# A change to a kernel

A Trainium2 kernel in raw Bass. Each change is traced through the code before it is run; then its result is given, and at the end why.

## The inputs

From the reference program:

~~~python
kernel_name = 'mk_early_fusion_d1_tok_img1024_r4_a6e3a4'
~~~

The reference program's inputs, by name, type and shape:

~~~text
x: float32 [32, 3, 96, 96]
txt: float32 [32, 77, 256]
L0_tok_W: float32 [256, 768]
L0_tok_b: float32 [256]
L0_tok_cls_token: float32 [1, 1, 256]
L0_tok_pos_enc: float32 [1, 37, 256]
L0_attn_Wq: float32 [256, 1024]
L0_attn_Wk: float32 [256, 1024]
L0_attn_Wv: float32 [256, 1024]
L0_attn_Wo: float32 [1024, 256]
L0_ffn_router_w: float32 [256, 8]
L0_ffn_router_b: float32 [8]
L0_ffn_w1: float32 [8, 256, 1024]
L0_ffn_b1: float32 [8, 1024]
L0_ffn_w2: float32 [8, 1024, 256]
L0_ffn_b2: float32 [8, 256]
~~~

## The kernel

This version passes the check below. Parts that the changes do not touch are left out, as marked.

~~~python
from contextlib import ExitStack
import concourse.bass as bass
from concourse import mybir
F32 = mybir.dt.float32
F32R = mybir.dt.float32r
BF16 = mybir.dt.bfloat16
I32 = mybir.dt.int32
ALU = mybir.AluOpType
ACT = mybir.ActivationFunctionType
AX = mybir.AxisListType
B, CH, IMG = 32, 3, 96
PX = 16
NPS = IMG // PX
NP = NPS * NPS
TXT = 77
T = 1 + NP + TXT
D = 256
H, DK = 16, 64
HD = H * DK
E, HID = 8, 1024
TOPK = 2
CAP = -(-B * T * 5 // (4 * E))
EPS = 1e-5
SCALE = DK ** -0.5
NEG = -3.0e38
OUT_OF_RANGE = 16384.0
GB = 4
G = B // GB
GT = GB * T
KC = D // 128
HP = H // 2
PAIRS = HP * GB // 2
PR = CH * PX
HPX = PX // 2
ROW = 272
GATE0, ID = D, D + E
CT = CAP // T
MC = HID // 128
SPLIT_N = (288, CAP - 288)
FIRST_TILES = SPLIT_N[0] // T
SLOT_PARTS = ((0, 3), (3, CT - 3))
XJOBS = [(k, part) for part in SLOT_PARTS for k in range(KC)]
EB = 8
AHEAD = 2
ROUTE_PARTS = (2, 5, 5, 6, 5, 5)
ROUTE_STEPS = sum(ROUTE_PARTS)
CONSTS, SMALL = 9, 64
PIX_ROWS = 16 * CH * GB // 2
TOKENS = 16 * 4
assert CAP == CT * T and GT <= 512 and IMG == NPS * PX
def build(nc, x, txt, tokW, tok_b, cls_token, pos_enc, Wq, Wk, Wv, Wo,
          router_w, router_b, w1, b1, w2, b2, out, slots):
    ctx = ExitStack()
    with ctx:
        def sem(name):
            return ctx.enter_context(nc.semaphore(name))
        base_addr = -(-nc.sbuf_base // 32) * 32
        used = [base_addr]
        def place(name, shape, dt=F32):
            size = 2 if dt == BF16 else 4
            for n in shape[1:]:
                size *= n
            t = nc.alloc_sbuf_tensor_at(name, shape, dt, offset=used[0])
            used[0] += -(-size // 32) * 32
            return t
# ... lines 66 to 72 left out
        mask = place("mask", [T, T])
# ... lines 74 to 89 left out
        xn = place("xn", [T, GB, D])
        hx = place("hx", [T, GB, D])
        h2 = place("h2", [T, GB, D])
        xT_hi = place("xT_hi", [128, KC, GT], F32R)
        xT_lo = place("xT_lo", [128, KC, GT], F32R)
        qT = place("qT", [128, 2, GT])
        kT = place("kT", [128, 2, GB, 2, T])
        vv = place("vv", [T, GB, HD])
        sm = place("sm", [T, 2, 4, T])
        pr = place("pr", [T, 4, 4, T])
        pT = place("pT", [T, 2, 4, T])
        oT_at = used[0]
        oT_hi = place("oT_hi", [128, HP, GT], F32R)
        oT_lo = place("oT_lo", [128, HP, GT], F32R)
        oT_end = used[0]
        x2T = nc.alloc_sbuf_tensor_at("x2T", [128, KC, GT], F32, offset=x2T_at)
        rows = place("rows", [T, GB, ROW])
        mx = place("mx", [T, 2, 4])
# ... lines 108 to 131 left out
        before = place("before", [T, GB + 1, E], BF16)
# ... lines 133 to 163 left out
        def psum(name):
            return ctx.enter_context(nc.psum_tensor(name, [128, 512], F32))
        bank = [psum(f"bank{i}") for i in range(3)]
        score_bank = [psum(f"score_bank{i}") for i in range(2)]
        pT_bank = psum("pT_bank")
        o_bank = [psum(f"o_bank{i}") for i in range(2)]
        ident_zero, ident_done = sem("ident_zero"), sem("ident_done")
        mask_zero, consts_done = sem("mask_zero"), sem("consts_done")
        fill_done, base_zero, key_pad = sem("fill_done"), sem("base_zero"), sem("key_pad")
        tokW_in, b1_in, small_in = sem("tokW_in"), sem("b1_in"), sem("small_in")
        stage_a_in, stage_b_in = sem("stage_a_in"), sem("stage_b_in")
        stage_a_hi, stage_b_hi = sem("stage_a_hi"), sem("stage_b_hi")
        stage_a_lo, stage_b_lo = sem("stage_a_lo"), sem("stage_b_lo")
        rows_in = [sem(f"rows_in{i}") for i in range(2)]
        pix_in, tokens_in = sem("pix_in"), sem("tokens_in")
        embedded, embT_done, packed = sem("embedded"), sem("embT_done"), sem("packed")
        slots_cleared, out_set = sem("slots_cleared"), sem("out_set")
        filled = sem("filled")
        act_drained, dve_drained = sem("act_drained"), sem("dve_drained")
        scores_done, max_done, bias_done = sem("scores_done"), sem("max_done"), sem("bias_done")
        exp_done, recip_done, normed = sem("exp_done"), sem("recip_done"), sem("normed")
        pT_done, pT_copied = sem("pT_done"), sem("pT_copied")
        o_done, o_hi, o_lo = sem("o_done"), sem("o_hi"), sem("o_lo")
        based, first_based, hx_done = sem("based"), sem("first_based"), sem("hx_done")
        stats1, moments1, vareps1, rstd1_done, xn_done = (sem(n) for n in ("stats1", "moments1", "vareps1", "rstd1_done", "xn_done"))
        stats2, moments2, vareps2, rstd2_done, xn2_done = (sem(n) for n in ("stats2", "moments2", "vareps2", "rstd2_done", "xn2_done"))
        routed, lexp_done = sem("routed"), sem("lexp_done")
        dispatched = sem("dispatched")
        waits_passed = sem("waits_passed")
        b2_in, meta_done = sem("b2_in"), sem("meta_done")
        slots_in = [sem(f"slots_in{i}") for i in range(2)]
        w1_hi_done, w1_lo_done, w2_hi_done, w2_lo_done = (sem(n) for n in ("w1_hi_done", "w1_lo_done", "w2_hi_done", "w2_lo_done"))
        w1_in, w2_in = sem("w1_in"), sem("w2_in")
        e_filled, gelu_done, hid_hi_done, hid_done = (sem(n) for n in ("e_filled", "gelu_done", "hid_hi_done", "hid_done"))
        xs_hi, xs_done, y_done, gated, added = (sem(n) for n in ("xs_hi", "xs_done", "y_done", "gated", "added"))
        block = ctx.enter_context(nc.Block())
        START = ([("W", "a")] * 4 + [("B", "d"), ("E", "d")] + [("X", "ad")] * 2
                 + [("V", "a"), ("V", "d")] * GB + [("Q", "d"), ("K", "ad"), ("Q", "d")])
        AT_E, AT_Y, AT_L, AT_X = 1, 8, 12, 13
        V_FIRST = {AT_X + 1: (0,), AT_X + 2: (1, 2), AT_X + 3: (3,)}
        V_SECOND = {PAIRS + 1: (0, 1), PAIRS + 2: (2, 3)}
        STATS2, MOMENTS2, NORM2 = {1: (0, 1), 2: (2, 3)}, 3, {5: (0, 1), 6: (2, 3)}
        STATS1, MOMENTS1, NORM1 = {7: (0, 1), 8: (2, 3)}, 8, {10: (0, 1), 11: (2, 3)}
        AT_PACK = 10
        AT_BASE, AT_RSTD1, AT_RSTD2 = 5, 9, 4
        WO_AT, WO_PARTS = 4, 4
        ROUTE_AT = {AT_L + 3: 1, PAIRS: 2, PAIRS + 1: 3, PAIRS + 2: 4}
        LAST_QK = PAIRS - 3
        def next_qk(n):
            return "KQ"[n % 2], n // 2 + 1 + n % 2
        def body_jobs(first, last):
            jobs = []
            for n in range(PAIRS + 3):
                if n < LAST_QK:
                    jobs.append(next_qk(n) + (("ad", "d")[n % 2],))
                if not last and n == AT_E:
                    jobs.append(("E", 0, "d"))
                if not first and n == AT_Y:
                    jobs += [("Y", 0, "a"), ("Y", 1, "d")]
                if not first and n == AT_L:
                    jobs.append(("L", 0, "d"))
                if not last and n == AT_X:
                    jobs += [("X", 0, "ad"), ("X", 1, "ad")]
                if not last:
                    jobs += [("V", 2 * b, "a") for b in V_FIRST.get(n, ())]
                    jobs += [("V", 2 * b + 1, "d") for b in V_SECOND.get(n, ())]
            if not first:
                jobs.append(("C", 0, "d"))
            jobs += [("O", 0, "d"), ("O", 1, "d")]
            if not last:
                jobs += [("Q", 0, "d"), ("K", 0, "ad"), ("Q", 1, "d")]
            return jobs
        START_JOBS = []
        seen = {}
        for name, by in START:
            START_JOBS.append((name, seen.get(name, 0), by))
            seen[name] = seen.get(name, 0) + 1
        END_JOBS = [("Y", 0, "a"), ("Y", 1, "d"), ("L", 0, "d"), ("C", 0, "d")]
        FIRST, STEADY, LAST = body_jobs(True, False), body_jobs(False, False), body_jobs(False, True)
        def count(jobs, engine=None):
            return sum(1 for j in jobs if engine is None or engine in j[2])
        def before_body(g, engine=None):
            n = count(START_JOBS, engine)
            if isinstance(g, int) and g == 0:
                return n
            n += count(FIRST, engine)
            k = count(STEADY, engine)
            return (g * k) + (n - k)
        def sequence(g):
            if isinstance(g, int) and g == 0:
                return START_JOBS + FIRST, len(START_JOBS)
            own = LAST if isinstance(g, int) and g == G - 1 else STEADY
            prev = START_JOBS + FIRST + STEADY
            return prev + own, len(prev)
        class Jobs:
            def __init__(self, where):
                if isinstance(where, str) and where == "start":
                    self.seq, self.at, self.g = START_JOBS, 0, None
                elif isinstance(where, str):
                    self.seq = START_JOBS + FIRST + STEADY * (G - 2) + LAST + END_JOBS
                    self.at, self.g = len(self.seq) - len(END_JOBS), None
                else:
                    self.seq, self.at = sequence(where)
                    self.g = where
            def index(self, name, k):
                for i in range(self.at, len(self.seq)):
                    if self.seq[i][:2] == (name, k):
                        return i
                raise KeyError((name, k))
            def bank(self, name, k):
                return bank[self.index(name, k) % len(bank)]
            def total(self, i, engine=None):
                own = count(self.seq[self.at:i + 1], engine) if i >= self.at else -count(self.seq[i + 1:self.at], engine)
                if self.g is None:
                    return count(self.seq[:i + 1], engine)
                return before_body(self.g, engine) + own
            def last_before(self, name, k):
                return max(i for i in range(self.at) if self.seq[i][:2] == (name, k))
            def filled(self, name, k):
                return self.total(self.index(name, k))
            def emptied(self, i):
                sems = {"a": act_drained, "d": dve_drained}
                return [(sems[e], self.total(i, e)) for e in self.seq[i][2]]
            def drained(self, name, k):
                return self.emptied(self.index(name, k))
            def bank_free(self, name, k):
                i = self.index(name, k) - len(bank)
                return self.emptied(i) if i >= 0 else []
        NF, NX = 2 * MC, len(XJOBS)
        ebanks = bank + score_bank + [pT_bank] + o_bank
        EXPERT_JOBS = [("S", 0, i) for i in range(NX)]
# ... lines 295 to 299 left out
        def ebank(name, e, k):
            return ebanks[EXPERT_JOBS.index((name, e, k)) % EB]
        def e_count(name, e, k):
            return EXPERT_JOBS.index((name, e, k)) + 1
        def ebank_free(name, e, k):
            i = EXPERT_JOBS.index((name, e, k)) - EB
            if i < 0:
                return []
            was, f, n = EXPERT_JOBS[i]
            return [{"H": (gelu_done, NF * f + n + 1), "S": (xs_done, NX * f + n + 1), "Y": (y_done, CT * f + n + 1)}[was]]
        def pair(g, n):
            return g * PAIRS + n
        def wait_all(eng, waits):
            for s, v in waits:
                eng.wait_ge(s, v)
        def halves(out_ap, a, b, start, stop, pe):
            pe.matmul(out_ap, a[0], b[0], start=start, stop=False)
            pe.matmul(out_ap, a[0], b[1], start=False, stop=False)
            return pe.matmul(out_ap, a[1], b[0], start=False, stop=stop)
        def wait_apart(eng, *waits):
            for s, v in waits:
                eng.wait_ge(s, v)
            if not all(isinstance(v, int) for _, v in waits):
                eng.sem_inc(waits_passed, 1)
        def attention_over(eng):
            eng.wait_ge(dispatched, 16 * TOPK * B)
            eng.wait_ge(out_set, 16 * G)
        @block.sync
        def _(sp):
            def load_pixels(g):
                for b in range(GB):
                    for c in range(CH):
                        src = x[bass.ds(GB * g + b, 1), c].rearrange("b (n r) w -> r (b n) w", r=PX)
                        sp.dma_start(pix[2 * PX * c:2 * PX * (c + 1):2, b, :, :], src).then_inc(rows_in[b // 2], 16)
                flat = pix[:, :, :, :].rearrange("p b n w -> p (b n w)")
                half = GB // 2 * NPS * IMG
                for i in range(2):
                    sp.wait_ge(rows_in[i], PIX_ROWS * (g + 1))
                    end = (i + 1) * half - HPX
                    start = 0 if i == 0 else half - HPX
                    sp.dma_start(flat[1:2 * PR:2, start:end], flat[0:2 * PR:2, start + HPX:end + HPX]).then_inc(pix_in, 16)
            def load_text(g):
                sp.dma_start(hraw[1 + NP:T, :, :], txt[bass.ts(g, GB)].rearrange("b t d -> t b d")).then_inc(tokens_in, 16)
                sp.dma_start(hraw[0:1, :, :], cls_token.broadcast_to([1, GB, D])).then_inc(tokens_in, 16)
            def place_patches():
                for q in range(2):
                    sp.dma_start(hraw[1:1 + NP, q:GB:2, :], emb[q * NP:(q + 1) * NP, :, :]).then_inc(tokens_in, 16)
            def set_out(g):
                sp.dma_start(out[bass.ts(g, GT), :].rearrange("(b t) d -> t b d", t=T), h2[:, :, :]).then_inc(out_set, 16)
            sp.dma_start(tok_raw[:, :, :], tokW.rearrange("(c p) f -> p c f", p=128)).then_inc(tokW_in, 16)
            load_pixels(0)
# ... lines 351 to 356 left out
            load_pixels(1)
            sp.wait_ge(fill_done, 2)
            for e in range(E):
                sp.dma_start(slots[e * CAP:(e + 1) * CAP, :].rearrange("(t p) r -> p t r", p=T), fill[:, :, :]).then_inc(slots_cleared, 16)
# ... lines 361 to 363 left out
            def body(g, first=False, last=False):
# ... lines 365 to 371 left out
                if not first:
                    wait_all(sp, jobs.emptied(jobs.last_before("O", 1)))
                    set_out(g - 1)
                if not last:
# ... lines 376 to 387 left out
            def load_w1(e):
                sp.dma_start(stage_a[:, :].rearrange("p (c n) -> p c n", c=KC), w1[bass.ds(e, 1)].rearrange("e (c p) n -> p (e c) n", p=128)).then_inc(w1_in, 16)
            def load_w2(e):
                sp.dma_start(stage_b[:, :].rearrange("p (c n) -> p c n", c=MC), w2[bass.ds(e, 1)].rearrange("e (c p) n -> p (e c) n", p=128)).then_inc(w2_in, 16)
            def load_slots(e):
                sp.dma_start(xs[e % 2][:, :, :], slots[e * CAP:(e + 1) * CAP, :].rearrange("(t p) r -> p t r", p=T)).then_inc(slots_in[e % 2], 16)
# ... lines 394 to 412 left out
        def _(pool):
            def after(*waits):
                wait_apart(pool, *waits)
            pool.memset(ident[:, :], 0.0).then_inc(ident_zero, 1)
            pool.wait_ge(ident_zero, 1)
            pool.affine_select(out=ident[:, :], in_=ident[:, :], compare_op=ALU.not_equal, fill=1.0, base=0,
                               pattern=[[-1, 128]], channel_multiplier=1).then_inc(ident_done, 1)
            pool.memset(fill[:, :, :], 0.0).then_inc(fill_done, 1)
            pool.memset(base[:, :], 0.0).then_inc(base_zero, 1)
            pool.memset(brow[:, :], 0.0).then_inc(base_zero, 1)
            pool.wait_ge(fill_done, 1)
            pool.iota(fill[:, :, ID:ID + 1], pattern=[[T, CT], [1, 1]], base=B * T, channel_multiplier=1,
                      allow_small_or_imprecise_dtypes=True).then_inc(fill_done, 1)
            pool.memset(mask[:, :], 0.0).then_inc(mask_zero, 1)
            pool.memset(upto[:, :], 1.0).then_inc(mask_zero, 1)
            pool.memset(ones[:, :], 1.0).then_inc(consts_done, 1)
# ... lines 429 to 436 left out
            pool.iota(io8[:, :, :], pattern=[[0, GB], [1, E]], base=-E, channel_multiplier=0,
                      allow_small_or_imprecise_dtypes=True).then_inc(consts_done, 1)
            pool.iota(tokid[:, :], pattern=[[T, GB]], base=0, channel_multiplier=1,
                      allow_small_or_imprecise_dtypes=True).then_inc(consts_done, 1)
            pool.wait_ge(small_in, SMALL)
            pool.tensor_tensor(base[0:1 + NP, :], base[0:1 + NP, :], brow[0:1 + NP, :], ALU.add).then_inc(consts_done, 1)
            def add_base(g, half):
                if half == 0:
                    after((tokens_in, TOKENS * (g + 1)), (consts_done, CONSTS))
                b = slice(2 * half, 2 * half + 2)
                pool.tensor_tensor(hraw[:, b, :], hraw[:, b, :], base[:, None, :].broadcast_to([T, 2, D]), ALU.add).then_inc(based, 1)
            def rstd(k, moments, vareps, done, mv, ve, out_t):
                after((moments, k + 1))
                pool.tensor_scalar(ve[:, :], mv[:, :, 1], EPS, 1.0, ALU.add, ALU.mult).then_inc(vareps, 1)
                after((vareps, k + 1))
                pool.tensor_tensor(out_t[:, :], ve[:, :], neg_half[:, :], ALU.pow).then_inc(done, 1)
            def dispatch(k, i):
                after((routed, ROUTE_STEPS * (k + 1)), (slots_cleared, 16 * (E + 1)))
                b, j = divmod(i, TOPK)
                pool.indirect_dma_start(slots, bass.IndirectOffsetOnAxis(ap=slot[:, j, b:b + 1], axis=0),
                                        rows[:, b, :], None, bounds_check=E * CAP - 1, oob_is_err=False).then_inc(dispatched, 16)
# ... lines 458 to 491 left out
            def add_results(e):
                for t in range(CT):
                    pool.wait_ge(gated, CT * e + t + 1)
                    pool.indirect_dma_start(out, bass.IndirectOffsetOnAxis(ap=dest[e % 2][:, t:t + 1], axis=0),
                                            yout[:, t, :], None, compute_op=ALU.add).then_inc(added, 16)
# ... lines 497 to 501 left out
        def _(act):
            act.dma_start(b1_raw[:, :], b1.rearrange("e (m p) -> (e m) p", p=128)).then_inc(b1_in, 16)
            def drain(jobs, name, k, dst, src, **kw):
                act.wait_ge(filled, jobs.filled(name, k))
                act.activation(dst, src, ACT.Copy, **kw).then_inc(act_drained, 1)
            def drain_x(jobs, k):
                drain(jobs, "X", k, xT_hi[:, k, :], jobs.bank("X", k)[:, 0:GT])
            def drain_k(jobs, c):
                drain(jobs, "K", c, kT[0:DK, c % 2, :, 0, :], jobs.bank("K", c)[0:DK, 0:GT].rearrange("p (b t) -> p b t", b=GB))
            def drain_v(jobs, b):
                drain(jobs, "V", 2 * b, vv[:, b, 0:512], jobs.bank("V", 2 * b)[0:T, :])
            def drain_y(jobs):
                drain(jobs, "Y", 0, x2T[:, 0, :], jobs.bank("Y", 0)[:, 0:GT])
            def pack(g):
                act.wait_ge(pix_in, 32 * (g + 1))
                if not (isinstance(g, int) and g == 0):
                    act.wait_ge(embedded, g)
                act.activation(tok[:, :, :], pix[:, :, :, :].rearrange("p b n w -> p (b n w)").rearrange("p (t j) -> p j t", j=PX)[:, 0:HPX, :],
                               ACT.Copy).then_inc(packed, 1)
# ... lines 521 to 525 left out
            act.dma_start(router_bb[:, :, :], router_b.rearrange("(o b e) -> o b e", o=1, b=1).broadcast_to([T, GB, E])).then_inc(small_in, 16)
            act.wait_ge(base_zero, 2)
            act.dma_start(base[0:1 + NP, :], pos_enc[0, :, :]).then_inc(small_in, 16)
            act.dma_start(brow[1:1 + NP, :], tok_b.rearrange("(o d) -> o d", o=1).broadcast_to([NP, D])).then_inc(small_in, 16)
# ... lines 530 to 537 left out
            act.activation(wqkv_hi[:, :, HD:2 * HD], stage_a[:, :].rearrange("p (c n) -> p c n", c=KC), ACT.Copy).then_inc(stage_a_hi, 1)
            for k in range(KC):
                drain_x(jobs, k)
            pack(1)
            for b in range(GB):
                drain_v(jobs, b)
            act.wait_ge(key_pad, 1)
            drain_k(jobs, 0)
            def router_exp(k):
                act.wait_ge(routed, ROUTE_STEPS * k + ROUTE_PARTS[0])
                act.activation(ex[:, :, :], ls[:, :, :], ACT.Exp).then_inc(lexp_done, 1)
            def body(g, first=False, last=False):
                jobs = Jobs(g)
                for n in range(PAIRS + 3):
                    if 1 <= n <= LAST_QK and n % 2 == 1:
                        drain_k(jobs, n // 2 + 1)
                    if not first and n == AT_Y + 1:
                        drain_y(jobs)
# ... lines 556 to 561 left out
                    if 3 <= n:
                        m = n - 3
                        c, b = m // 2, 2 * (m % 2)
                        if first and m == 0:
                            act.wait_ge(slots_cleared, 16 * (E + 1))
                        act.wait_ge(o_done, pair(g, m + 1))
                        act.activation(oT_hi[:, c, b * T:(b + 2) * T], o_bank[m % 2][:, 0:2 * T], ACT.Copy).then_inc(o_hi, 1)
                    if 2 <= n < PAIRS + 2:
                        m = n - 2
                        act.wait_ge(pT_done, pair(g, m + 1))
                        act.activation(pT[:, m % 2, :, :], pT_bank[0:T, 0:4 * T].rearrange("p (i q) -> p i q", i=4), ACT.Copy).then_inc(pT_copied, 1)
                    if n < PAIRS:
                        act.wait_ge(bias_done, pair(g, n + 1))
                        if not (first and n < 4):
                            act.wait_ge(pT_done, pair(g, n - 3))
                        for i in range(4):
                            a = act.activation(pr[:, n % 4, i, :], sm[:, n % 2, i, :], ACT.Exp, bias=nb[:, n % 2, i:i + 1],
# ... lines 579 to 598 left out
            def split_w1(e, k):
                if k == 0:
                    act.wait_ge(w1_in, 16 * (e + 1))
                c = slice(k % 2 * 512, k % 2 * 512 + 512)
                act.activation(w1_hi[:, k // 2, c], stage_a[:, :].rearrange("p (c n) -> p c n", c=KC)[:, k // 2, c], ACT.Copy).then_inc(w1_hi_done, 1)
            def split_w2(e, k):
                if k == 0:
                    act.wait_ge(w2_in, 16 * (e + 1))
                c = slice(2 * k, 2 * k + 2)
                act.activation(w2_hi[e % 2][:, c, :], stage_b[:, :].rearrange("p (c n) -> p c n", c=MC)[:, c, :], ACT.Copy).then_inc(w2_hi_done, 1)
            def drain_slots(e):
                for i, (k, (t0, nt)) in enumerate(XJOBS):
                    act.wait_ge(e_filled, e_count("S", e, i))
                    act.activation(xsT_hi[:, k, t0 * T:(t0 + nt) * T], ebank("S", e, i)[:, 0:nt * T], ACT.Copy).then_inc(xs_hi, 1)
            def first_layer(e):
                for j in range(NF):
                    i, m = divmod(j, MC)
                    if e == 0 and j in (1, 3, 5, 7):
                        split_w2(0, j // 2)
                    act.wait_ge(e_filled, e_count("H", e, j))
                    if NF * e + j >= 4:
                        act.wait_ge(hid_done, NF * e + j - 3)
                    act.activation(gl[:, j % 4, 0:SPLIT_N[i]], ebank("H", e, j)[:, 0:SPLIT_N[i]], ACT.Gelu,
                                   bias=b1T[:, MC * e + m:MC * e + m + 1]).then_inc(gelu_done, 1)
            def gate_results(e, t):
                act.wait_ge(y_done, CT * e + t + 1)
                if t == 0 and e > 0:
                    act.wait_ge(added, 16 * CT * e)
                act.activation(yout[:, t, :], ysum[:, t, :], ACT.Copy, scale=gate[e % 2][:, t:t + 1]).then_inc(gated, 1)
# ... lines 628 to 647 left out
        def _(dve):
            def split_low(lo, whole, hi, done):
                dve.tensor_tensor(lo, whole, hi.bitcast(F32), ALU.subtract).then_inc(done, 1)
            def drain(jobs, name, k, dst, src):
                dve.wait_ge(filled, jobs.filled(name, k))
                dve.tensor_copy(dst, src).then_inc(dve_drained, 1)
            def drain_x(jobs, k):
                dve.wait_ge(filled, jobs.filled("X", k))
                dve.wait_ge(act_drained, jobs.total(jobs.index("X", k), "a"))
                split_low(xT_lo[:, k, :], jobs.bank("X", k)[:, 0:GT], xT_hi[:, k, :], dve_drained)
            def drain_q(jobs, c):
                drain(jobs, "Q", c, qT[:, c % 2, :], jobs.bank("Q", c)[:, 0:GT])
            def drain_k(jobs, c):
                drain(jobs, "K", c, kT[DK:128, c % 2, :, 1, :], jobs.bank("K", c)[DK:128, 0:GT].rearrange("p (b t) -> p b t", b=GB))
            def drain_v(jobs, b):
                drain(jobs, "V", 2 * b + 1, vv[:, b, 512:1024], jobs.bank("V", 2 * b + 1)[0:T, :])
            def drain_o(jobs, g, k):
                dve.wait_ge(filled, jobs.filled("O", k))
                if not (isinstance(g, int) and g == 0):
                    dve.wait_ge(out_set, 16 * g)
                dve.tensor_tensor(h2[:, 2 * k:2 * k + 2, :], jobs.bank("O", k)[0:T, :].rearrange("p (b d) -> p b d", b=2),
                                  hx[:, 2 * k:2 * k + 2, :], ALU.add).then_inc(dve_drained, 1)
            def statistics(b, src, st, stats):
                dve.bn_stats(st[:, b, :], src[:, b, :]).then_inc(stats, 1)
            def moments(k, st, mv, stats, done):
                wait_apart(dve, (stats, GB * k + GB))
                for b in range(GB):
                    i = dve.bn_aggr(mv[:, b, :], st[:, b, :])
                i.then_inc(done, 1)
            def normalise(b, dst, src, mv, rstd, done):
                dve.tensor_scalar(dst, src, mv[:, b, 0:1], rstd[:, b:b + 1], ALU.subtract, ALU.mult).then_inc(done, 1)
            def drain_embedded(g):
                dve.wait_ge(embedded, g + 1)
                dve.tensor_copy(embT[:, :, :], score_bank[0][:, 0:KC * GB * NP].rearrange("p (k t) -> p k t", k=KC)).then_inc(embT_done, 1)
            def drain_e(jobs):
                drain(jobs, "E", 0, emb[:, :, :], jobs.bank("E", 0)[0:2 * NP, :].rearrange("p (k d) -> p k d", k=2))
            dve.memset(kT[:, :, :, :, :], 0.0).then_inc(key_pad, 1)
            jobs = Jobs("start")
            drain(jobs, "B", 0, b1T[:, :], jobs.bank("B", 0)[:, 0:E * MC])
            dve.wait_ge(stage_a_hi, 1)
            split_low(wqkv_lo[:, :, 2 * HD:], stage_a[:, :].rearrange("p (c n) -> p c n", c=KC), wqkv_hi[:, :, 2 * HD:], stage_a_lo)
            drain_embedded(0)
            drain_e(jobs)
# ... lines 691 to 707 left out
            dve.wait_ge(stage_a_hi, 2)
            split_low(wqkv_lo[:, :, HD:2 * HD], stage_a[:, :].rearrange("p (c n) -> p c n", c=KC), wqkv_hi[:, :, HD:2 * HD], stage_a_lo)
            for b in range(GB):
                drain_v(jobs, b)
            drain_embedded(1)
            drain_q(jobs, 0)
            dve.wait_ge(key_pad, 1)
            drain_k(jobs, 0)
            drain_q(jobs, 1)
            dve.wait_ge(consts_done, CONSTS)
            def over_experts(ap):
                return ap[:, :, None].broadcast_to([T, GB, E])
            def route(jobs, k, part):
                at = [ROUTE_STEPS * k + sum(ROUTE_PARTS[:part])]
                made = [0]
                def step(ins):
                    ins.then_inc(routed, 1)
                    made[0] += 1
                def latest():
                    dve.wait_ge(routed, at[0] + made[0])
# ... lines 728 to 783 left out
            def normalise_rows(k, b):
                dve.wait_ge(rstd2_done, k + 1)
                normalise(b, rows[:, b, 0:D], h2[:, b, :], mv2, rstd2, xn2_done)
            def body(g, first=False, last=False):
                jobs = Jobs(g)
                for n in range(PAIRS + 3):
                    if 1 <= n <= LAST_QK:
                        name, c = next_qk(n - 1)
                        (drain_k if name == "K" else drain_q)(jobs, c)
                    if not last and n == AT_E + 1:
                        drain_e(jobs)
                    if not first and n == AT_Y + 1:
                        drain(jobs, "Y", 1, x2T[:, 1, :], jobs.bank("Y", 1)[:, 0:GT])
                    if not first and n == AT_L + 1:
                        route(jobs, g - 1, 0)
                    if not last and n == AT_X:
                        for k in range(KC):
                            drain_x(jobs, k)
                    if n < PAIRS:
                        wait_apart(dve, (scores_done, pair(g, n + 1)))
                        for i in range(4):
                            m = dve.tensor_tensor_reduce(sm[:, n % 2, i, :], score_bank[n % 2][0:T, i * T:(i + 1) * T], mask[:, :],
                                                         1.0, NEG, ALU.add, ALU.max, mx[:, n % 2, i:i + 1])
                        m.then_inc(max_done, 1)
                        dve.wait_ge(max_done, pair(g, n + 1))
                        dve.tensor_scalar(nb[:, n % 2, :], mx[:, n % 2, :], -SCALE, None, ALU.mult).then_inc(bias_done, 1)
                    if 1 <= n <= PAIRS:
                        dve.wait_ge(exp_done, pair(g, n))
                        dve.reciprocal(rc[:, (n - 1) % 4, :], rs[:, (n - 1) % 4, :]).then_inc(recip_done, 1)
                    if 3 <= n:
                        m = n - 3
                        c, b = m // 2, 2 * (m % 2)
                        dve.wait_ge(o_hi, pair(g, m + 1))
                        split_low(oT_lo[:, c, b * T:(b + 2) * T], o_bank[m % 2][:, 0:2 * T], oT_hi[:, c, b * T:(b + 2) * T], o_lo)
                    if first and n - 1 - WO_AT in range(WO_PARTS):
# ... lines 819 to 830 left out
                    if not last:
# ... lines 832 to 842 left out
                        for b in V_SECOND.get(n, ()):
                            drain_v(jobs, b)
                if not last and not (isinstance(g, int) and g == G - 2):
                    drain_embedded(g + 2)
                if not first:
                    route(jobs, g - 1, 5)
                for k in range(2):
                    drain_o(jobs, g, k)
                    if last:
                        dve.wait_ge(dve_drained, jobs.total(jobs.index("O", k), "d"))
                        for b in (2 * k, 2 * k + 1):
                            statistics(b, h2, st2, stats2)
                if not last:
                    drain_q(jobs, 0)
                    drain_k(jobs, 0)
                    drain_q(jobs, 1)
                if not first:
                    wait_apart(dve, (dispatched, 16 * TOPK * GB * g))
            body(0, first=True)
            for g in range(1, G - 2):
                body(g)
            body(G - 2)
            body(G - 1, last=True)
            jobs = Jobs("end")
            moments(G - 1, st2, mv2, stats2, moments2)
# ... lines 868 to 872 left out
            def w1_low(e):
                for k in range(4):
                    c = slice(k % 2 * 512, k % 2 * 512 + 512)
                    dve.wait_ge(w1_hi_done, 4 * e + k + 1)
                    split_low(w1_lo[:, k // 2, c], stage_a[:, :].rearrange("p (c n) -> p c n", c=KC)[:, k // 2, c], w1_hi[:, k // 2, c], w1_lo_done)
            def w2_low(e, k):
                c = slice(2 * k, 2 * k + 2)
                dve.wait_ge(w2_hi_done, 4 * e + k + 1)
                split_low(w2_lo[e % 2][:, c, :], stage_b[:, :].rearrange("p (c n) -> p c n", c=MC)[:, c, :], w2_hi[e % 2][:, c, :], w2_lo_done)
            def drain_slots(e):
                for i, (k, (t0, nt)) in enumerate(XJOBS):
                    dve.wait_ge(xs_hi, NX * e + i + 1)
                    split_low(xsT_lo[:, k, t0 * T:(t0 + nt) * T], ebank("S", e, i)[:, 0:nt * T],
                              xsT_hi[:, k, t0 * T:(t0 + nt) * T], xs_done)
# ... lines 887 to 902 left out
            def second_layer(e, t):
                dve.wait_ge(e_filled, e_count("Y", e, t))
                if e == 0 and t == 0:
                    dve.wait_ge(b2_in, 16)
                if e > 0:
                    dve.wait_ge(gated, CT * (e - 1) + t + 1)
                dve.tensor_tensor(ysum[:, t, :], ebank("Y", e, t)[0:T, 0:D], b2b[:, e, :], ALU.add).then_inc(y_done, 1)
# ... lines 910 to 925 left out
        def _(pe):
            def claim(jobs, name, k):
                wait_all(pe, jobs.bank_free(name, k))
                return jobs.bank(name, k)
            def embed(g):
                pe.wait_ge(packed, g + 1)
                if not (isinstance(g, int) and g < 2):
                    pe.wait_ge(max_done, pair(g - 1, 0))
                elif g == 1:
                    pe.wait_ge(embT_done, 1)
                for k in range(KC):
                    for j in range(HPX):
                        m = pe.matmul(score_bank[0][:, k * GB * NP:(k + 1) * GB * NP], embW[:, j, k * 128:(k + 1) * 128], tok[:, j, :],
                                      start=(j == 0), stop=(j == HPX - 1))
                m.then_inc(embedded, 1)
            def transpose_patches(jobs, g):
                pe.wait_ge(embT_done, g + 1)
                dst = claim(jobs, "E", 0)
                for i in range(2):
                    for k in range(KC):
                        o = i * D + k * 128
                        m = pe.transpose(dst[0:2 * NP, o:o + 128], embT[:, k, i * 2 * NP:(i + 1) * 2 * NP], ident[:, :])
                m.then_inc(filled, 1)
            def transpose_tokens(jobs, name, src, k):
                dst = claim(jobs, name, k)
                for b in range(GB):
                    m = pe.transpose(dst[:, b * T:(b + 1) * T], src[:, b, k * 128:(k + 1) * 128], ident[0:T, 0:T])
                m.then_inc(filled, 1)
            def project(jobs, name, c):
                dst = claim(jobs, name, c)[:, 0:GT]
                col = (0 if name == "Q" else HD) + c * 128
                for k in range(KC):
                    m = halves(dst, (wqkv_hi[:, k, col:col + 128], wqkv_lo[:, k, col:col + 128]),
                               (xT_hi[:, k, :], xT_lo[:, k, :]), k == 0, k == KC - 1, pe)
                m.then_inc(filled, 1)
            def project_v(jobs, i):
                b, half = divmod(i, 2)
                if i == 0:
                    wait_all(pe, jobs.drained("X", KC - 1))
                    dst = jobs.bank("V", i)[0:T, :]
                else:
                    dst = claim(jobs, "V", i)[0:T, :]
                col = 2 * HD + half * 512
                for k in range(KC):
                    m = halves(dst, (xT_hi[:, k, b * T:(b + 1) * T], xT_lo[:, k, b * T:(b + 1) * T]),
                               (wqkv_hi[:, k, col:col + 512], wqkv_lo[:, k, col:col + 512]), k == 0, k == KC - 1, pe)
                m.then_inc(filled, 1)
            def project_o(jobs, i):
                dst = claim(jobs, "O", i)
                for b in (2 * i, 2 * i + 1):
                    for c in range(HP):
                        m = halves(dst[0:T, (b % 2) * D:(b % 2 + 1) * D],
                                   (oT_hi[:, c, b * T:(b + 1) * T], oT_lo[:, c, b * T:(b + 1) * T]),
                                   (wo_hi[:, c, :], wo_lo[:, c, :]), c == 0, c == HP - 1, pe)
                m.then_inc(filled, 1)
# ... lines 981 to 1005 left out
            project(jobs, "Q", 0)
            pe.wait_ge(stage_a_lo, 2)
            project(jobs, "K", 0)
            project(jobs, "Q", 1)
            pe.wait_ge(consts_done, CONSTS)
            pe.wait_ge(small_in, SMALL)
            pe.wait_ge(key_pad, 1)
            def scores(g, n, jobs, first):
                c, b0 = n // 2, 2 * (n % 2)
                if b0 == 0:
                    wait_all(pe, jobs.emptied(jobs.last_before("K", 0) if c == 0 else jobs.index("K", c)))
                if n == 0 and not (isinstance(g, int) and g == G - 1):
                    pe.wait_ge(embT_done, g + 2)
                elif not (first and n < 2):
                    pe.wait_ge(max_done, pair(g, n - 1))
                for b in range(2):
                    m = pe.matmul(score_bank[n % 2][0:T, b * 2 * T:(b + 1) * 2 * T], qT[:, c % 2, (b0 + b) * T:(b0 + b + 1) * T],
                                  kT[:, c % 2, b0 + b, :, :], start=True, stop=True)
                m.then_inc(scores_done, 1)
            def transpose_probs(g, n, first):
                pe.wait_ge(normed, pair(g, n + 1))
                if not (first and n < 1):
                    pe.wait_ge(pT_copied, pair(g, n))
                for i in range(4):
                    m = pe.transpose(pT_bank[0:T, i * T:(i + 1) * T], pr[:, n % 4, i, :], ident[0:T, 0:T])
                m.then_inc(pT_done, 1)
            def weigh_values(g, n, first):
                c, b0 = n // 2, 2 * (n % 2)
                pe.wait_ge(pT_copied, pair(g, n + 1))
                if not (first and n < 2):
                    pe.wait_ge(o_lo, pair(g, n - 1))
                for b in range(2):
                    for h in range(2):
                        v0 = (2 * c + h) * DK
                        m = pe.matmul(o_bank[n % 2][h * DK:(h + 1) * DK, b * T:(b + 1) * T], vv[:, b0 + b, v0:v0 + DK], pT[:, n % 2, 2 * b + h, :],
                                      start=True, stop=True)
                m.then_inc(o_done, 1)
            def logits(jobs):
                if jobs.index("Y", 1) + len(bank) > jobs.index("L", 0):
                    wait_all(pe, jobs.drained("Y", 0) + jobs.drained("Y", 1))
                    dst = jobs.bank("L", 0)
                else:
                    dst = claim(jobs, "L", 0)
                for b in range(GB):
                    for c in range(KC):
                        m = pe.matmul(dst[0:T, b * E:(b + 1) * E], x2T[:, c, b * T:(b + 1) * T], router_sb[:, c, :], start=(c == 0), stop=(c == KC - 1))
                m.then_inc(filled, 1)
            def count_places(jobs, k):
                pe.wait_ge(routed, ROUTE_STEPS * k + sum(ROUTE_PARTS[:5]))
                dst = claim(jobs, "C", 0)[0:T, 0:GB * E]
                pe.matmul(dst, upto[:, :], chosen[:, :, :], start=True, stop=False)
                pe.matmul(dst, ones[:, :], before[:, 0:GB, :], start=False, stop=True).then_inc(filled, 1)
            def body(g, first=False, last=False):
                jobs = Jobs(g)
                for k in (2 * GB - 2, 2 * GB - 1):
                    wait_all(pe, jobs.emptied(jobs.last_before("V", k)))
                for n in range(PAIRS + 3):
                    if not last and n == AT_X:
# ... lines 1064 to 1093 left out
                if first:
                    pe.wait_ge(stage_b_lo, 1 + WO_PARTS)
                pe.wait_ge(o_lo, pair(g, PAIRS))
                for k in range(2):
                    project_o(jobs, k)
# ... lines 1099 to 1113 left out
            def e_claim(name, e, k):
                wait_all(pe, ebank_free(name, e, k))
                return ebank(name, e, k)
            def transpose_slots(e):
                pe.wait_ge(slots_in[e % 2], 16 * (e // 2 + 1))
                for i, (k, (t0, nt)) in enumerate(XJOBS):
                    dst = e_claim("S", e, i)
                    for t in range(nt):
                        m = pe.transpose(dst[:, t * T:(t + 1) * T], xs[e % 2][:, t0 + t, k * 128:(k + 1) * 128], ident[0:T, 0:T])
                    m.then_inc(e_filled, 1)
            def first_layer(e):
                pe.wait_ge(w1_lo_done, 4 * (e + 1))
                for j in range(NF):
                    if j in (0, MC):
                        pe.wait_ge(xs_done, NX * e + (KC if j == 0 else NX))
                    i, m_ = divmod(j, MC)
                    dst = e_claim("H", e, j)
                    s, w = SPLIT_N[0] * i, SPLIT_N[i]
                    for k in range(KC):
                        m = halves(dst[:, 0:w], (w1_hi[:, k, m_ * 128:(m_ + 1) * 128], w1_lo[:, k, m_ * 128:(m_ + 1) * 128]),
                                   (xsT_hi[:, k, s:s + w], xsT_lo[:, k, s:s + w]), k == 0, k == KC - 1, pe)
                    m.then_inc(e_filled, 1)
            def second_layer(e, t):
                if t in (0, FIRST_TILES):
                    pe.wait_ge(hid_done, NF * e + (MC if t == 0 else NF))
                dst = e_claim("Y", e, t)
                for m_ in range(MC):
                    m = halves(dst[0:T, 0:D], (hid_hi[:, m_, t * T:(t + 1) * T], hid_lo[:, m_, t * T:(t + 1) * T]),
                               (w2_hi[e % 2][:, m_, :], w2_lo[e % 2][:, m_, :]), m_ == 0, m_ == MC - 1, pe)
                m.then_inc(e_filled, 1)
# ... lines 1144 to 1151 left out
_INS = ["x", "txt", "L0_tok_W", "L0_tok_b", "L0_tok_cls_token", "L0_tok_pos_enc", "L0_attn_Wq", "L0_attn_Wk",
        "L0_attn_Wv", "L0_attn_Wo", "L0_ffn_router_w", "L0_ffn_router_b", "L0_ffn_w1", "L0_ffn_b1", "L0_ffn_w2",
        "L0_ffn_b2"]
def kernel(**inputs):
# ... lines 1156 to 1160 left out
    for name in _INS:
        a = np.ascontiguousarray(inputs[name])
        arrays[f"in_{name}_dram"] = a
        args.append(nc.dram_tensor(f"in_{name}_dram", a.shape, mybir.dt.from_np(a.dtype), kind="ExternalInput").ap())
    out = nc.dram_tensor("out_dram", (B * T + CAP, D), F32, kind="ExternalOutput").ap()
    slots = nc.dram_tensor("slots_dram", (E * CAP, ROW), F32).ap()
# ... lines 1167 to 1170 left out
~~~

## The check

Each version is built for the chip and then run in the instruction-level simulator with its race detector on. The run must end, and the outputs must be finite and agree with the reference within bounds. A version can fail by a data race, a semaphore race, a deadlock, NaN or inf, wrong values, a read of memory that it has not written, or a refusal by the build. The simulator fills memory that was never written with NaN and refuses most reads of bytes that still belong to an earlier tile.

## Change 1, to the kernel above

~~~diff
--- before.py
+++ after.py
@@ -93,7 +93,7 @@
         xT_hi = place("xT_hi", [128, KC, GT], F32R)
         xT_lo = place("xT_lo", [128, KC, GT], F32R)
         qT = place("qT", [128, 2, GT])
-        kT = place("kT", [128, 2, GB, 2, T])
+        kT = place("kT", [128, 2, GT])
         vv = place("vv", [T, GB, HD])
         sm = place("sm", [T, 2, 4, T])
         pr = place("pr", [T, 4, 4, T])
@@ -169,7 +169,7 @@
         o_bank = [psum(f"o_bank{i}") for i in range(2)]
         ident_zero, ident_done = sem("ident_zero"), sem("ident_done")
         mask_zero, consts_done = sem("mask_zero"), sem("consts_done")
-        fill_done, base_zero, key_pad = sem("fill_done"), sem("base_zero"), sem("key_pad")
+        fill_done, base_zero = sem("fill_done"), sem("base_zero")
         tokW_in, b1_in, small_in = sem("tokW_in"), sem("b1_in"), sem("small_in")
         stage_a_in, stage_b_in = sem("stage_a_in"), sem("stage_b_in")
         stage_a_hi, stage_b_hi = sem("stage_a_hi"), sem("stage_b_hi")
@@ -198,7 +198,7 @@
         xs_hi, xs_done, y_done, gated, added = (sem(n) for n in ("xs_hi", "xs_done", "y_done", "gated", "added"))
         block = ctx.enter_context(nc.Block())
         START = ([("W", "a")] * 4 + [("B", "d"), ("E", "d")] + [("X", "ad")] * 2
-                 + [("V", "a"), ("V", "d")] * GB + [("Q", "d"), ("K", "ad"), ("Q", "d")])
+                 + [("V", "a"), ("V", "d")] * GB + [("Q", "d"), ("K", "a"), ("Q", "d")])
         AT_E, AT_Y, AT_L, AT_X = 1, 8, 12, 13
         V_FIRST = {AT_X + 1: (0,), AT_X + 2: (1, 2), AT_X + 3: (3,)}
         V_SECOND = {PAIRS + 1: (0, 1), PAIRS + 2: (2, 3)}
@@ -215,7 +215,7 @@
             jobs = []
             for n in range(PAIRS + 3):
                 if n < LAST_QK:
-                    jobs.append(next_qk(n) + (("ad", "d")[n % 2],))
+                    jobs.append(next_qk(n) + (("a", "d")[n % 2],))
                 if not last and n == AT_E:
                     jobs.append(("E", 0, "d"))
                 if not first and n == AT_Y:
@@ -231,7 +231,7 @@
                 jobs.append(("C", 0, "d"))
             jobs += [("O", 0, "d"), ("O", 1, "d")]
             if not last:
-                jobs += [("Q", 0, "d"), ("K", 0, "ad"), ("Q", 1, "d")]
+                jobs += [("Q", 0, "d"), ("K", 0, "a"), ("Q", 1, "d")]
             return jobs
         START_JOBS = []
         seen = {}
@@ -507,7 +507,7 @@
             def drain_x(jobs, k):
                 drain(jobs, "X", k, xT_hi[:, k, :], jobs.bank("X", k)[:, 0:GT])
             def drain_k(jobs, c):
-                drain(jobs, "K", c, kT[0:DK, c % 2, :, 0, :], jobs.bank("K", c)[0:DK, 0:GT].rearrange("p (b t) -> p b t", b=GB))
+                drain(jobs, "K", c, kT[:, c % 2, :], jobs.bank("K", c)[:, 0:GT])
             def drain_v(jobs, b):
                 drain(jobs, "V", 2 * b, vv[:, b, 0:512], jobs.bank("V", 2 * b)[0:T, :])
             def drain_y(jobs):
@@ -541,7 +541,6 @@
             pack(1)
             for b in range(GB):
                 drain_v(jobs, b)
-            act.wait_ge(key_pad, 1)
             drain_k(jobs, 0)
             def router_exp(k):
                 act.wait_ge(routed, ROUTE_STEPS * k + ROUTE_PARTS[0])
@@ -657,8 +656,6 @@
                 split_low(xT_lo[:, k, :], jobs.bank("X", k)[:, 0:GT], xT_hi[:, k, :], dve_drained)
             def drain_q(jobs, c):
                 drain(jobs, "Q", c, qT[:, c % 2, :], jobs.bank("Q", c)[:, 0:GT])
-            def drain_k(jobs, c):
-                drain(jobs, "K", c, kT[DK:128, c % 2, :, 1, :], jobs.bank("K", c)[DK:128, 0:GT].rearrange("p (b t) -> p b t", b=GB))
             def drain_v(jobs, b):
                 drain(jobs, "V", 2 * b + 1, vv[:, b, 512:1024], jobs.bank("V", 2 * b + 1)[0:T, :])
             def drain_o(jobs, g, k):
@@ -681,7 +678,6 @@
                 dve.tensor_copy(embT[:, :, :], score_bank[0][:, 0:KC * GB * NP].rearrange("p (k t) -> p k t", k=KC)).then_inc(embT_done, 1)
             def drain_e(jobs):
                 drain(jobs, "E", 0, emb[:, :, :], jobs.bank("E", 0)[0:2 * NP, :].rearrange("p (k d) -> p k d", k=2))
-            dve.memset(kT[:, :, :, :, :], 0.0).then_inc(key_pad, 1)
             jobs = Jobs("start")
             drain(jobs, "B", 0, b1T[:, :], jobs.bank("B", 0)[:, 0:E * MC])
             dve.wait_ge(stage_a_hi, 1)
@@ -711,8 +707,6 @@
                 drain_v(jobs, b)
             drain_embedded(1)
             drain_q(jobs, 0)
-            dve.wait_ge(key_pad, 1)
-            drain_k(jobs, 0)
             drain_q(jobs, 1)
             dve.wait_ge(consts_done, CONSTS)
             def over_experts(ap):
@@ -789,7 +783,8 @@
                 for n in range(PAIRS + 3):
                     if 1 <= n <= LAST_QK:
                         name, c = next_qk(n - 1)
-                        (drain_k if name == "K" else drain_q)(jobs, c)
+                        if name == "Q":
+                            drain_q(jobs, c)
                     if not last and n == AT_E + 1:
                         drain_e(jobs)
                     if not first and n == AT_Y + 1:
@@ -802,7 +797,7 @@
                     if n < PAIRS:
                         wait_apart(dve, (scores_done, pair(g, n + 1)))
                         for i in range(4):
-                            m = dve.tensor_tensor_reduce(sm[:, n % 2, i, :], score_bank[n % 2][0:T, i * T:(i + 1) * T], mask[:, :],
+                            m = dve.tensor_tensor_reduce(sm[:, n % 2, i, :], score_bank[i % 2][0:T, (2 * (n % 2) + i // 2) * T:(2 * (n % 2) + i // 2 + 1) * T], mask[:, :],
                                                          1.0, NEG, ALU.add, ALU.max, mx[:, n % 2, i:i + 1])
                         m.then_inc(max_done, 1)
                         dve.wait_ge(max_done, pair(g, n + 1))
@@ -854,7 +849,6 @@
                             statistics(b, h2, st2, stats2)
                 if not last:
                     drain_q(jobs, 0)
-                    drain_k(jobs, 0)
                     drain_q(jobs, 1)
                 if not first:
                     wait_apart(dve, (dispatched, 16 * TOPK * GB * g))
@@ -1009,7 +1003,6 @@
             project(jobs, "Q", 1)
             pe.wait_ge(consts_done, CONSTS)
             pe.wait_ge(small_in, SMALL)
-            pe.wait_ge(key_pad, 1)
             def scores(g, n, jobs, first):
                 c, b0 = n // 2, 2 * (n % 2)
                 if b0 == 0:
@@ -1019,8 +1012,10 @@
                 elif not (first and n < 2):
                     pe.wait_ge(max_done, pair(g, n - 1))
                 for b in range(2):
-                    m = pe.matmul(score_bank[n % 2][0:T, b * 2 * T:(b + 1) * 2 * T], qT[:, c % 2, (b0 + b) * T:(b0 + b + 1) * T],
-                                  kT[:, c % 2, b0 + b, :, :], start=True, stop=True)
+                    for h in range(2):
+                        o, head = (2 * (n % 2) + b) * T, slice(h * DK, (h + 1) * DK)
+                        tokens = slice((b0 + b) * T, (b0 + b + 1) * T)
+                        m = pe.matmul(score_bank[h][0:T, o:o + T], qT[head, c % 2, tokens], kT[head, c % 2, tokens], start=True, stop=True)
                 m.then_inc(scores_done, 1)
             def transpose_probs(g, n, first):
                 pe.wait_ge(normed, pair(g, n + 1))
~~~

### Trace

1. The hunks, in order.
 - `kT` shrinks from `[128, 2, GB, 2, T]` to `[128, 2, GT]`.
 - Semaphore `key_pad` goes.
 - K jobs in `START`, the `body_jobs` loop and its tail become "a" instead of "ad".
 - ACT `drain_k` copies all 128 partitions of the bank to `kT[:, c % 2, :]`, and its `key_pad` wait goes.
 - DVE `drain_k`, the `kT` memset, the `key_pad` wait and the three `drain_k` calls go.
 - The DVE max reads `score_bank[i % 2]` at columns from `(2 * (n % 2) + i // 2) * T`.
 - PE drops its `key_pad` wait. `scores` becomes four matmuls, with head h on partitions 64h to 64h+63, into `score_bank[h]` at column `(2 * (n % 2) + b) * T`.

2. Sizes. NPS = 6, NP = 36, T = 1 + 36 + 77 = 114, GT = 456, PAIRS = 8 * 4 // 2 = 16, LAST_QK = 13. `kT` falls from 2*4*2*114*4 = 7296 to 2*456*4 = 3648 bytes per partition, so later buffers move down and space only grows. Both shapes are whole multiples of 32 bytes.

3. Is every byte of the new `kT` written before it is read? ACT writes `kT[:, c % 2, :]` as 128 x 456, from `jobs.bank("K", c)[:, 0:GT]`, which `project` fills over 128 output rows. The zero padding existed because a single matmul contracted both heads over 128 rows. Each new matmul contracts only `head`, 64 rows, so no zeros are required. `scores` with `b0 == 0` waits on `jobs.emptied(...)` of that K job, which now yields `act_drained` alone, and ACT is the sole writer. That read is covered.

4. Do the drain counts still agree? `emptied` and `total` derive from the job strings. At the start, K 0 now counts once on ACT and zero times on DVE; ACT's `drain_k(jobs, 0)` remains and DVE's call is gone. In the body, n even gives K with "a", n odd gives Q with "d". At DVE iteration n = 1, `next_qk(0)` is K and is skipped; at n = 2, `next_qk(1)` is Q 1 and is drained. At n = 13, `next_qk(12)` is K 7, skipped by DVE, drained by ACT since 13 is odd. The tail has Q, K, Q with two DVE drains; ACT's tail drain lies in omitted lines, but that side was already in "ad". No printed wait exceeds its increments, and the printed `key_pad` waits leave with its only printed increment. No deadlock arises here.

5. Can ACT overwrite `kT` while older scores read it? K c lands in slot c % 2, last used by chunk c-2. ACT waits on `filled` of K c, incremented by a PE matmul. K c is claimed in iteration 2(c-1), whereas chunk c-2 scores are pairs 2c-4 and 2c-3, issued in earlier iterations. The Trainium skill's TensorE page states that matmuls start and complete in program order, so that increment comes after those reads. This holds for the upper 64 partitions too, which moved from DVE to ACT.

6. Are the new matmuls legal? Both operands start at partition 0 or 64, matching row tiles 0 and 64. Outputs start at partition 0 and cover 114 rows. The greatest column is (2*1+1)*114 + 114 = 456, inside 512. Could two row tiles write one bank concurrently? Head 0 always goes to bank 0 and head 1 to bank 1, so within `scores` row tiles never share a bank. `start=True` clears written-bits of the bank, but each output is a single complete matmul, so no partial sum is lost.

7. Does DVE read the right columns? For i = 2b + h, `i % 2` = h and `i // 2` = b. With n = 1, i = 3: bank 1, columns 342 to 455, exactly where PE puts b = 1, h = 1. The pairing is right, and the values are those the padded matmul produced, in the order `pr` and `weigh_values` expect.

8. Which PE writes can meet which DVE reads? Formerly pair n used only `score_bank[n % 2]`. Now every pair touches both banks, and the parity of n chooses only columns 0 to 227 or 228 to 455. `scores` waits `pe.wait_ge(max_done, pair(g, n - 1))`, which proves that pairs up to n-2 have been read.
 - First trip, g = 0: n = 0 waits `embT_done` >= 2. For n = 1, `elif not (first and n < 2)` is false, so there is no `max_done` wait.
 - DVE passes `scores_done` >= 1 once pair 0 is written and begins reading banks 0 and 1 at columns 0 to 227. PE is free to write pair 1 to the same banks at 228 to 455.
 - Middle trip, n = 7, g = 0: PE needs `max_done` >= 6, so pair 5 is finished; DVE may be reading pair 6 (columns 0 to 227) in both banks as pair 7 arrives in them.
 - Last trip, n = 15: `max_done` >= 14 leaves pair 14 unread in the same two banks.

9. Does another wait order them? The bytes are disjoint, but the partitions are 0 to 113 on both sides: same bank, same quadrants. The Trainium skill's PSUM page says a TensorE write and a VectorE read of one bank and quadrant collide even at different columns, so column halves give no protection. The PE body's call order is in omitted lines. `transpose_probs` for pair n-1 would imply its max through `normed`, but only if it precedes `scores(n)`. The printed `max_done` bound of n-1 and the two-deep `sm` indicate that scores are meant to run one pair ahead. The job claims look at banks three jobs back, whose DVE drains lie before the max of pair n-1. No printed line orders them.

10. Group edges. `embed` writes `score_bank[0]` only after `max_done` reaches `pair(g - 1, 0)`, all reads of earlier groups; n = 0 then waits for `embT_done`. For the final group, n = 0 waits only `pair(g, -1)`, so pair 15 of the preceding group may be under read in both banks: the same exposure once more.

11. Weighing. The `kT` rewrite, drain counts, column mapping and row tiles close. What stays open is PE writing pair n into both score banks while DVE may still read pair n-1 from them, first at n = 1 of the first group. Values would otherwise be correct and nothing hangs, so the forecast is a PSUM bank conflict reported as a data race. The remaining doubt is the omitted PE call order.

Verdict before the run: it fails with a data race (chance of passing: 17 in 100).

### Result

The version failed with a data race.

~~~text
RaceCondition: Single-core race (core 0)
READ(qT_76) without proper synchronization with prior op WRITE(qT_76) which is DVE instruction #27, but this READ is only synchronized with DVE instructions through #26.
Prior Instruction I-3941 : DVE TensorCopy wait:S[filled]>=17 out=[dt.float32@qT_76_set:[[912, 128], [1, 456]]] in=[dt.float32@bank1_set:[[512, 128], [1, 456]]]  update:S[dve_drained]++1
Current Instruction I-7424 :  PE Matmult wait:S[embT_done]>=2 out=[dt.float32@score_bank0_set:[[512, 114], [1, 114]]] in=[dt.float32@kT_77_set:[[912, 64], [1, 114]], dt.float32@qT_76_set:[[912, 64], [1, 114]]] start_tensor_calc=True stop_tensor_calc=True tile_size=(64, 128) tile_position=(0, 0) 
~~~

## Trying a fix

PE instruction I-7424, `scores` for pair 0, reads `qT`, which DVE instruction #27 wrote; PE is ordered only through #26. That writer waits `filled` >= 17: 16 START jobs precede Q 0. `scores` waits only for K. With K as "ad", DVE drained Q 0 before K 0, and Q c before K c, so K's `dve_drained` count covered Q. Changing K to "a" removed that cover. A repair must wait for Q c itself: `last_before` for chunks 0 and 1, whose Q jobs precede the body, `index` from chunk 2. Restoring "ad" would undo the single drain. Trace steps 8 to 10 show a separate exposure in the same function: the two-pair `max_done` distance no longer matches banks chosen by head. It needs a one-pair distance.

~~~diff
--- before.py
+++ after.py
@@ -1008,8 +1008,9 @@
                 if b0 == 0:
                     wait_all(pe, jobs.emptied(jobs.last_before("K", 0) if c == 0 else jobs.index("K", c)))
+                    wait_all(pe, jobs.emptied(jobs.last_before("Q", c) if c < 2 else jobs.index("Q", c)))
                 if n == 0 and not (isinstance(g, int) and g == G - 1):
                     pe.wait_ge(embT_done, g + 2)
-                elif not (first and n < 2):
-                    pe.wait_ge(max_done, pair(g, n - 1))
+                else:
+                    pe.wait_ge(max_done, pair(g, n))
                 for b in range(2):
                     for h in range(2):
~~~

Every chunk now waits for its own Q drain, and pair n is written only after DVE has read pair n-1 from both score banks. DVE drains Q c in iteration 2c-2, before pair 2c is needed, so the counts should be reachable. The stronger `max_done` wait could deadlock if the left-out PE order puts something DVE needs behind `scores`; the printed stages suggest otherwise. Another left-out reader that leaned on the K drain, or a buffer overlap, remains possible. Chance of passing: 82 in 100.

The patched version passed the check.

The run confirms that the Q wait removes the reported race; no chip ran the patched version. It cures the `qT` fault. "A repair must wait for Q c itself" is too strict from chunk 1 on: there the old `max_done` wait at n = 2c already counts the max of pair 2c-2, which DVE issues after it drains Q c. By the printed lines only chunk 0 needs the new wait. The one-pair `max_done` wait gives up writing pair n while DVE reads pair n-1; no run tested that hunk alone, and whether the left-out PE order made it necessary is a guess. "DVE drains Q c in iteration 2c-2" holds from chunk 2; Q 0 and Q 1 are drained before the body.

## Why change 1 failed

Engines run in parallel and only semaphores order them, as the architecture page of the Trainium skill states. A consumer therefore needs a wait that covers the writer of each operand. Before the change, the K job's `dve_drained` wait did that for `qT` by way of DVE's FIFO queue. A chip could read stale `qT` without it; how often was not run.

The score banks fall under the PSUM rule of step 9, by bank and quadrant. Before the change, pair parity chose the bank, so a two-pair `max_done` distance kept PE's write and DVE's read in different banks.

The trace in hindsight. The outcome was forecast right, but from another cause than the one reported. Step 3 saw that `emptied` "now yields `act_drained` alone" but asked only about `kT`; `qT`, written by DVE, lost its wait there.

Step 4 is false in "`next_qk(1)` is Q 1": it gives Q 2. Step 11 is false in "What stays open is PE writing pair n into both score banks": the `qT` read was open too, and is the pair reported. Its "Values would otherwise be correct" fails for the same reason: a stale `qT` gives wrong scores.

Step 10 is false for the final group, "pair 15 of the preceding group may be under read": the printed `pe.wait_ge(o_lo, pair(g, PAIRS))` before `project_o` in the preceding body waits for a DVE instruction that follows pair 15's max.

The score-bank doubt of steps 8 and 9 was not run to a result. Step 9 rested on the left-out PE body and on a guess from the depth of `sm`. The patched version lacks that exposure: it waits `max_done` at `pair(g, n)`, or, at n = 0 of every group but the last, the `embT_done` that follows the previous group's reads.

To carry over. When a job moves from two engines to one, list every buffer its consumer reads and find which remaining wait covers each writer, including buffers written earlier on the engine that no longer takes part.
